# A change to a kernel

A Trainium2 kernel in raw Bass. Each change is traced through the code before it is run; then its result is given, and at the end why.

## The inputs

From the reference program:

~~~python
kernel_name = 'mk_xattn_ffn_d2_seqx_r8_7dc8a7'
~~~

The reference program's inputs, by name, type and shape:

~~~text
x: float32 [4, 256, 256]
itok_BxS_13_99985: int32 [4, 256]
ctx_2048: float32 [4, 256, 256]
itok_BxS_0_1023: int32 [4, 256]
L0_ffn_router_w: float32 [16, 256]
L0_ffn_w_gate: float32 [16, 256, 176]
L0_ffn_w_up: float32 [16, 256, 176]
L0_ffn_w_down: float32 [16, 176, 256]
L0_ffn_sh_gate: float32 [256, 704]
L0_ffn_sh_up: float32 [256, 704]
L0_ffn_sh_down: float32 [704, 256]
L0_ffn_sh_gate_w: float32 [256, 1]
L1_xattn_W_kvc: float32 [256, 64]
L1_xattn_W_dq: float32 [256, 96]
L1_xattn_W_uq: float32 [96, 2048]
L1_xattn_W_qr: float32 [96, 1024]
L1_xattn_W_uk: float32 [64, 2048]
L1_xattn_W_kr: float32 [64, 64]
L1_xattn_W_uv: float32 [64, 2048]
L1_xattn_W_o: float32 [2048, 256]
L1_ffn_w_gate: float32 [1024, 256]
L1_ffn_w_up: float32 [1024, 256]
L1_ffn_w_down: float32 [256, 1024]
~~~

## The kernel

This version passes the check below. Parts that the changes do not touch are left out, as marked.

~~~python
from contextlib import ExitStack
import numpy as np
import concourse.bass as bass
from concourse import mybir
F32 = mybir.dt.float32
F32R = mybir.dt.float32r
BF16 = mybir.dt.bfloat16
I32 = mybir.dt.int32
U32 = mybir.dt.uint32
ALU = mybir.AluOpType
ACT = mybir.ActivationFunctionType
AX_X = mybir.AxisListType.X
P = 128
BANK = 512
B, S, D = 4, 256, 256
N = B * S
NT = N // P
TB = S // P
KD = D // P
HALF = N // 2
# ... lines 21 to 29 left out
H, HD, R, KVC, QC = 16, 128, 64, 64, 96
NPAIR = H // 2
LOOKBACK = 8
NEG = -1e30
SM_SCALE = float(np.float32(1.0) / np.sqrt(np.float32(HD + R)))
FI = 1024
NF = FI // P
# ... lines 37 to 39 left out
K_ID = 0
K_ONE = K_ID + P
# ... lines 42 to 44 left out
K_HAD = K_KEY + S
K_IOTA = K_HAD + P
K_MHALF = K_IOTA + E
K_RND = K_MHALF + NT
K_END = K_RND + 2
def odd(a):
    return bin(a).count("1") % 2 == 1
def build(nc, x_d, tok_d, seg_d, ctxT_d, router_d, gu_d, dn_d, kvc_d, dq_d, uq_d, uk_d, uv_d, qr_d, qrs_d,
# ... lines 53 to 55 left out
    with ctx:
        def sb(name, shape, dt=F32, scope=ctx):
            return scope.enter_context(nc.sbuf_tensor(name, shape, dt))
        def sem(name):
            return ctx.enter_context(nc.semaphore(name))
        bank = [ctx.enter_context(nc.psum_tensor(f"bank{i}", [P, BANK], F32)) for i in range(8)]
        X = sb("X", [P, NT, D])
        const = sb("const", [P, K_END])
        ident = const[:, K_ID:K_ID + P]
        ones = const[:, K_ONE:K_ONE + P]
# ... lines 66 to 68 left out
        had1 = const[:, K_HAD:K_HAD + P]
# ... lines 70 to 73 left out
        nrnd = const[:, K_RND + 1:K_RND + 2]
# ... lines 75 to 83 left out
        hn = sb("hn", [P, 2, D])
# ... lines 85 to 91 left out
        bscale = sb("bscale", [P, 3])
        brec = sb("brec", [P, 3])
        ax, xinv, xrec = [sb(n, [P, NT]) for n in ("ax", "xinv", "xrec")]
# ... lines 95 to 104 left out
        m.update(place(4096,
                       {"wo": ([P, H, D], F32)},
                       {"bits": ([P, 3, 2048], BF16)}))
        m.update(place(2048,
                       {"ctxT": ([P, KD, N], F32)},
                       {"bias": ([P, NT, S], F32)}))
        m.update(place(2 * KD * N,
                       {"H_hi": ([P, KD, N], F32R),
                        "H_lo": ([P, KD, N], F32R)},
                       {"xr": ([P, NT, D], F32)}))
        m.update(place(10240 + 7168,
                       {"aq_hi": ([QC, NPAIR, 2 * P], F32R),
                        "aq_lo": ([QC, NPAIR, 2 * P], F32R),
                        "bq_hi": ([QC, NPAIR, P], F32R),
                        "bq_lo": ([QC, NPAIR, P], F32R),
                        "vo_hi": ([P, NPAIR, D], F32R),
                        "vo_lo": ([P, NPAIR, D], F32R),
# ... lines 122 to 125 left out
                       {"hpB_hi": ([P, NF, HALF], F32R),
                        "hpB_lo": ([P, NF, HALF], F32R)}))
        wo, bits, ctxT, bias, H_hi, H_lo, xr, K_hi, K_lo, V_hi, V_lo = [m[k] for k in (
            "wo bits ctxT bias H_hi H_lo xr K_hi K_lo V_hi V_lo").split()]
# ... lines 130 to 142 left out
            ssum = sb("ssum", [P, 2, 4], F32, late)
            srec = sb("srec", [P, 2, 4], F32, late)
            pT_hi = sb("pT_hi", [P, 2, 2, 2 * S], F32R, late)
            pT_lo = sb("pT_lo", [P, 2, 2, 2 * S], F32R, late)
            o_hi = sb("o_hi", [P, 2, S], F32R, late)
            o_lo = sb("o_lo", [P, 2, S], F32R, late)
        last = ExitStack()
# ... lines 150 to 162 stand in the diff
            fm = sb("fm", [P, NT], F32, last)
            fu = sb("fu", [P, NT], F32, last)
            fi = sb("fi", [P, NT], F32, last)
            fr = sb("fr", [P, NT], F32, last)
            fs = sb("fs", [P, NT], F32, last)
            fo = sb("fo", [P, NT], F32, last)
        gu_raw = sb("gu_raw", [P, 2, 4 * P])
        dn_raw = sb("dn_raw", [P, 2, D])
        first = ExitStack()
        with first:
# ... lines 173 to 177 left out
            qr = sb("qr", [QC, NPAIR, 2 * R], F32, first)
            qrs = sb("qrs", [QC, NPAIR, 2 * R], F32, first)
# ... lines 180 to 187 left out
            with one:
                h1n = sb("h1n", [P, 2, D], F32, one)
                hT_hi = sb("hT_hi", [P, 2, KD, P], F32R, one)
                hT_lo = sb("hT_lo", [P, 2, KD, P], F32R, one)
                asel = sb("asel", [P, 2, D], F32, one)
                asil = sb("asil", [P, 2, D], F32, one)
                gpr = sb("gpr", [P, 2, D], F32, one)
# ... lines 195 to 201 left out
        with moe:
            gu_hi = sb("gu_hi", [P, 2, 4 * P], F32R, moe)
            gu_lo = sb("gu_lo", [P, 2, 4 * P], F32R, moe)
            dn_hi = sb("dn_hi", [P, 2, D], F32R, moe)
            dn_lo = sb("dn_lo", [P, 2, D], F32R, moe)
            sgB = sb("sgB", [P, N], F32, moe)
            combB = sb("combB", [P, 2, N], F32, moe)
            gsil = sb("gsil", [P, 2, HALF], F32, moe)
            gup = sb("gup", [P, 2, HALF], F32, moe)
            hid = sb("hid", [P, 2, HALF], F32, moe)
            hid_hi = sb("hid_hi", [P, 4, HALF], F32R, moe)
            hid_lo = sb("hid_lo", [P, 4, HALF], F32R, moe)
# ... lines 214 to 243 left out
        (ht3_p, ht3_a, ht3_v, qc_p, qc_a, qc_v, ab_p, rot_v, qm_v, qa_g, qh_a, ql_g, s_p, sm_v, nm_v, ex_a, rc_v,
         pn_g, pn_a, pt_p, ph_a, pl_v, o_p, oh_a, ol_v, y_p, x3_v) = [sem(n) for n in (
             "ht3_p ht3_a ht3_v qc_p qc_a qc_v ab_p rot_v qm_v qa_g qh_a ql_g s_p sm_v nm_v ex_a rc_v "
             "pn_g pn_a pt_p ph_a pl_v o_p oh_a ol_v y_p x3_v").split()]
        (had_a, hads_a, xa_v, xi_v, xs_v, xr_v, xt_p, xq_a, dg_v, db_p, db_a, bg_p, bu_p, bt_v, bs_a, bh_v, bhh_a,
         bhl_g, f_p, f1_a, ff_v, fm_v, fsc_v, fr_a, fc_v, ft_p, ft_a, fo_p, x4_v, outd) = [sem(n) for n in (
             "had_a hads_a xa_v xi_v xs_v xr_v xt_p xq_a dg_v db_p db_a bg_p bu_p bt_v bs_a bh_v bhh_a "
             "bhl_g f_p f1_a ff_v fm_v fsc_v fr_a fc_v ft_p ft_a fo_p x4_v outd").split()]
        block = ctx.enter_context(nc.Block())
        PREP = ([("kvT", n) for n in range(2)] + [("K", eo, n, ab) for eo in range(2) for n in range(2) for ab in range(2)]
                + [("V",)] + [("M", n) for n in range(2)] + [("VO", n) for n in range(NPAIR // 2)])
        NPREP = len(PREP)
        VT = 8
        UNITS = 2 * NCH
# ... lines 258 to 265 stand in the diff
            eng.matmul(out, w_hi, m_hi, start=first, stop=False, **kw)
            eng.matmul(out, w_hi, m_lo, start=False, stop=False, **kw)
            return eng.matmul(out, w_lo, m_hi, start=False, stop=last, **kw)
        @block.sync
        def _(sp):
            for i in range(2):
                sp.dma_start(X[:, 4 * i:4 * i + 4, :], x_d[:, 4 * i:4 * i + 4, :]).then_inc(xin[i], 16)
# ... lines 273 to 327 left out
            for t in range(NT):
                sp.wait_ge(x4_v, t + 1)
                sp.dma_start(out_d[t * P:(t + 1) * P, :], X[:, t, :]).then_inc(outd, 16)
            sp.wait_ge(outd, 16 * NT)
        @block.gpsimd
        def _(pool):
# ... lines 334 to 364 left out
            def share01(i):
# ... lines 366 to 369 left out
                pool.tensor_tensor(pr[:, r, 0:2, :], pr[:, r, 0:2, :],
                                   srec[:, r, 0:2].unsqueeze(2).to_broadcast([P, 2, S]), ALU.mult).then_inc(pn_g, 1)
            def q_add(i):
                r = i % 2
                pool.wait_ge(rot_v, i + 1)
                pool.wait_ge(qm_v, i + 1)
# ... lines 376 to 399 left out
            for v in range(2 * NF):
                pool.wait_ge(bhh_a, v + 1)
                n, c = divmod(v, NF)
                pool.tensor_tensor(hp_lo[n][:, c, :], hp[:, v % 2, :], hp_hi[n][:, c, :].bitcast(F32), ALU.subtract
                                   ).then_inc(bhl_g, 1)
        @block.scalar
        def _(act):
# ... lines 407 to 409 left out
            def copy(out, in_):
                return act.activation(out, in_, ACT.Copy)
            for k in range(KD):
                act.wait_ge(ctxin[k], 16)
                copy(ctx_hi[:, k, :], ctxT[:, k, :]).then_inc(cx_a, 1)
            act.wait_ge(tin, 48)
            copy(rw_hi[:, :, :], rw[:, :, :]).then_inc(rw_a, 1)
# ... lines 417 to 433 left out
            def hi_h(t, tp, ta, bk):
                act.wait_ge(tp, t + 1)
                copy(H_hi[:, :, t * P:(t + 1) * P],
                     bk[:, 0:D].rearrange("p (k q) -> p k q", k=KD)).then_inc(ta, 1)
# ... lines 438 to 449 left out
            copy(dq_hi[:, :, :], dq[:, :, :]).then_inc(wsp_a, 1)
            act.wait_ge(wq_in[2], 32)
            copy(aq_hi[:, :, R:3 * R], qr[:, :, :])
            copy(bq_hi[:, :, :], qrs[:, :, :]).then_inc(wsp_a, 1)
            for u, unit in enumerate(PREP):
                b = prep_bank(u)
                if unit[0] == "K":
                    _, eo, n, ab = unit
                    if ab:
                        act.wait_ge(kk_v, 2 * eo + n + 1)
                        copy(K_hi[:, eo, n * HALF:(n + 1) * HALF], kA[:, n, :]).then_inc(kh_a, 1)
                    continue
                act.wait_ge(pps_p, u + 1)
                if unit[0] == "kvT":
                    copy(kvT_hi[:, unit[1] * HALF:(unit[1] + 1) * HALF], b[0:KVC, :]).then_inc(pevac_a, 1)
                if unit[0] == "V":
                    act.wait_ge(vz_v, 1)
                    copy(V_hi[:, :, KVC:2 * KVC], b[:, :].rearrange("p (t c) -> p t c", t=NT)).then_inc(pevac_a, 1)
                if unit[0] == "M":
# ... lines 469 to 471 left out
                    copy(aq_hi[:, js, 3 * R:4 * R], src[:, :, 1, :]).then_inc(pevac_a, 1)
                if unit[0] == "VO":
                    copy(vo_hi[:, 2 * unit[1]:2 * unit[1] + 2, :], b[:, :].rearrange("p (j d) -> p j d", j=2)
                         ).then_inc(pevac_a, 1)
            def hi_gu(c):
# ... lines 477 to 479 left out
                copy(gu_hi[:, c % 2, :], gu_raw[:, c % 2, :]).then_inc(gh_a, 1)
            def hi_dn(c):
# ... lines 482 to 484 left out
                copy(dn_hi[:, c % 2, :], dn_raw[:, c % 2, :]).then_inc(dh_a, 1)
            act.wait_ge(pfree_v, NPREP)
            hi_gu(0)
            for n in range(2):
                act.wait_ge(z_p, n + 1)
                act.activation(sgB[:, n * HALF:(n + 1) * HALF], bank[4 + n][:, :], ACT.Tanh, scale=0.5
# ... lines 491 to 496 left out
            def hi_hid(v):
# ... lines 498 to 500 left out
                copy(hid_hi[:, v % 4, :], hid[:, v % 2, :]).then_inc(hh_a, 1)
            def ternary_round(i):
                act.wait_ge(bsc_v, i + 1)
                act.activation(bw[:, :], bw[:, :], ACT.Identity, bias=rnd[:, :], scale=brec[:, i:i + 1]
                               ).then_inc(bits_a, 1)
            def ternary_end(i):
                act.wait_ge(bc_v, i + 1)
                act.activation(bits[:, i, :], bw[:, :], ACT.Identity, bias=nrnd[:, :]).then_inc(bt_a, 1)
# ... lines 509 to 525 left out
            def hi_q(b_):
                act.wait_ge(qc_p, b_ + 1)
                copy(q_hi[:, b_ * S:(b_ + 1) * S], bank[3][0:QC, 0:S]).then_inc(qc_a, 1)
# ... lines 529 to 532 left out
            def hi_Q(i):
                act.wait_ge(qa_g, 2 * (i + 1))
                if i >= 2:
                    act.wait_ge(s_p, 2 * (i - 1))
                copy(Q_hi[:, i % 2, :], Q[:, i % 2, :]).then_inc(qh_a, 1)
            def exps(i):
# ... lines 539 to 541 left out
                for z in range(4):
                    e = act.activation(pr[:, i % 2, z, :], sc[:, i % 2, z, :], ACT.Exp, bias=nmax[:, i % 2, z:z + 1],
                                       scale=SM_SCALE, accum_out=ssum[:, i % 2, z:z + 1])
                    if z % 2:
                        e.then_inc(ex_a, 1)
            def share23(i):
                act.wait_ge(rc_v, 2 * i + 2)
                for z in range(2, 4):
                    e = act.activation(pr[:, i % 2, z, :], pr[:, i % 2, z, :], ACT.Copy,
                                       scale=srec[:, i % 2, z:z + 1])
                e.then_inc(pn_a, 1)
            def hi_p(i):
                for h in range(2):
                    act.wait_ge(pt_p, 2 * i + h + 1)
                    if i >= 2:
                        act.wait_ge(o_p, i - 1)
                    copy(pT_hi[:, i % 2, h, :], bank[4 + h][:, :]).then_inc(ph_a, 1)
            def hi_o(i):
                act.wait_ge(o_p, i + 1)
# ... lines 561 to 566 stand in the diff
                if 0 <= i - 1 < PAIRS:
                    hi_Q(i - 1)
                if 0 <= i - 3 < PAIRS:
                    exps(i - 3)
# ... lines 571 to 589 stand in the diff
            def hi_b(v):
                n, c = divmod(v, NF)
                act.wait_ge(bh_v, v + 1)
                copy(hp_hi[n][:, c, :], hp[:, v % 2, :]).then_inc(bhh_a, 1)
            def f_copy(t):
                act.wait_ge(f_p, 2 * (t + 1))
                if t >= 2:
                    act.wait_ge(ff_v, 2 * (t - 1))
                copy(f1[:, t % 2, :], bank[5][:, :]).then_inc(f1_a, 1)
            def f_round(t):
                act.wait_ge(fsc_v, t + 1)
                act.activation(F[:, t % 2, :], F[:, t % 2, :], ACT.Identity, bias=rnd[:, :], scale=fs[:, t:t + 1]
                               ).then_inc(fr_a, 1)
            def f_bits(t):
                for z in range(2):
                    act.wait_ge(ft_p, 2 * t + z + 1)
                    if t >= 2:
                        act.wait_ge(fo_p, t - 1)
# ... lines 608 to 625 stand in the diff
                return pe.transpose(out, in_, ident)
            def turn1(t):
                pe.wait_ge(hn_v, t + 1)
                if t >= 1:
                    pe.wait_ge(hT_v, t)
                for k in range(KD):
                    e = turn(bank[0][:, k * P:(k + 1) * P], h1n[:, t % 2, k * P:(k + 1) * P])
                e.then_inc(hT_p, 1)
            def turn2(t):
# ... lines 635 to 637 left out
                for k in range(KD):
                    e = turn(bank[1][:, k * P:(k + 1) * P], gpr[:, t % 2, k * P:(k + 1) * P])
                e.then_inc(gT_p, 1)
            def product1(t, b0, w_hi, w_lo, ready, free, done):
                pe.wait_ge(ready, t + 1)
                for z in range(2):
                    if t >= 1:
                        pe.wait_ge(free, NE0 * (t - 1) + 2 * z + 2)
                    cols = slice(z * BANK, (z + 1) * BANK)
                    for k in range(KD):
                        out = bank[b0 + z][:, :]
                        pe.matmul(out, w_hi[:, t % 2, k, :], ctx_hi[:, k, cols], start=(k == 0), stop=False)
                        pe.matmul(out, w_hi[:, t % 2, k, :], ctx_lo[:, k, cols], start=False, stop=False)
                        e = pe.matmul(out, w_lo[:, t % 2, k, :], ctx_hi[:, k, cols], start=False, stop=(k == KD - 1))
                    e.then_inc(done, 1)
            def turn3(t, ready, free, done, bk):
# ... lines 654 to 656 left out
                for k in range(KD):
                    e = turn(bk[:, k * P:(k + 1) * P], hn[:, t % 2, k * P:(k + 1) * P])
# ... lines 659 to 688 left out
            for u, unit in enumerate(PREP):
# ... lines 690 to 692 left out
                if unit[0] == "kvT":
                    cols = slice(unit[1] * HALF, (unit[1] + 1) * HALF)
                    for k in range(KD):
                        e = split3(pe, b[:, :], kvc_hi[:, k, :], kvc_lo[:, k, :], ctx_hi[:, k, cols],
                                   ctx_lo[:, k, cols], k == 0, k == KD - 1)
                elif unit[0] == "K":
                    _, eo, n, ab = unit
                    pe.wait_ge(kvT_v, n + 1)
                    cols = slice(n * HALF, (n + 1) * HALF)
                    e = split3(pe, b[:, :], kr_hi[:, 2 * eo + ab, :], kr_lo[:, 2 * eo + ab, :], kvT_hi[:, cols],
                               kvT_lo[:, cols], True, True)
                elif unit[0] == "V":
# ... lines 705 to 709 left out
                elif unit[0] == "M":
# ... lines 711 to 721 left out
            def shared_gate(n):
                for k in range(KD):
                    cols = slice(n * HALF, (n + 1) * HALF)
# ... lines 725 to 727 left out
            def gate_up(v):
                c, n = divmod(v, 2)
                pe.wait_ge(gl_g, c + 1)
                cols = slice(n * HALF, (n + 1) * HALF)
# ... lines 732 to 772 left out
            for t in range(NT):
# ... lines 774 to 777 left out
                if t % 2:
                    b_ = t // 2
                    pe.wait_ge(ht3_v, t + 1)
                    if b_ >= 1:
                        pe.wait_ge(qc_v, b_)
                    cols = slice(b_ * S, (b_ + 1) * S)
                    for k in range(KD):
                        e = split3(pe, bank[3][0:QC, 0:S], dq_hi[:, k, :], dq_lo[:, k, :],
                                   H_hi[:, k, cols], H_lo[:, k, cols], k == 0, k == KD - 1)
                    e.then_inc(qc_p, 1)
            pe.wait_ge(qc_v, B)
            pe.wait_ge(x2_v, NT)
            def queries(i):
                b_, j = divmod(i, NPAIR)
                cols = slice(b_ * S, (b_ + 1) * S)
                if i >= 1:
                    pe.wait_ge(qm_v, i)
                for h in range(2):
                    w = slice(h * P, (h + 1) * P)
                    split3(pe, bank[0][:, h * S:(h + 1) * S], aq_hi[:, j, w], aq_lo[:, j, w], q_hi[:, cols],
                           q_lo[:, cols], True, True)
                if i >= 1:
                    pe.wait_ge(rot_v, i)
                split3(pe, bank[1][:, 0:S], bq_hi[:, j, :], bq_lo[:, j, :], q_hi[:, cols], q_lo[:, cols], True, True
                       ).then_inc(ab_p, 1)
            def scores(i):
                b_, r = i // NPAIR, i % 2
                pe.wait_ge(ql_g, i + 1)
                for h in range(2):
                    if i >= 1:
                        pe.wait_ge(sm_v, 4 * (i - 1) + 2 * h + 2)
                    for u in range(TB):
                        w = slice(h * S + u * P, h * S + (u + 1) * P)
                        cols = slice(b_ * S, (b_ + 1) * S)
                        e = split3(pe, bank[2 + h][:, u * S:(u + 1) * S], Q_hi[:, r, w], Q_lo[:, r, w],
                                   K_hi[:, h, cols], K_lo[:, h, cols], True, True)
                    e.then_inc(s_p, 1)
            def turn_p(i):
                for h in range(2):
# ... lines 817 to 819 left out
                    for kc in range(TB):
                        for u in range(TB):
                            e = turn(bank[4 + h][:, kc * S + u * P:kc * S + (u + 1) * P],
                                     pr[:, i % 2, 2 * h + u, kc * P:(kc + 1) * P])
                    e.then_inc(pt_p, 1)
            def values(i):
                b_, r = i // NPAIR, i % 2
                if i >= 1:
                    pe.wait_ge(ol_v, i)
                for h in range(2):
                    pe.wait_ge(pl_v, 2 * i + h + 1)
                    c0 = 0 if h else KVC
                    for kc in range(TB):
                        w = (slice(None), TB * b_ + kc, slice(c0, c0 + P))
                        cols = slice(kc * S, (kc + 1) * S)
                        e = split3(pe, bank[6][:, 0:S], V_hi[w], V_lo[w], pT_hi[:, r, h, cols],
                                   pT_lo[:, r, h, cols], h == 0 and kc == 0, h == 1 and kc == TB - 1)
                e.then_inc(o_p, 1)
            def outputs(i):
                (b_, j), r = divmod(i, NPAIR), i % 2
                pe.wait_ge(ol_v, i + 1)
                if j == 0 and b_ >= 1:
                    pe.wait_ge(x3_v, TB * b_)
                for u in range(TB):
                    w = slice(u * P, (u + 1) * P)
                    e = split3(pe, bank[7][:, u * D:(u + 1) * D], o_hi[:, r, w], o_lo[:, r, w],
# ... lines 846 to 851 stand in the diff
                if i < PAIRS:
                    queries(i)
                if 0 <= i - 2 < PAIRS:
                    scores(i - 2)
                if 0 <= i - 4 < PAIRS:
# ... lines 857 to 884 stand in the diff
                n, x = divmod(t, NT // 2)
                tile = slice(x * P, (x + 1) * P)
                for z in range(2):
                    if t >= 1:
                        pe.wait_ge((ff_v, f1_a)[z], (2 * t, t)[z])
                    for r in range(4):
                        m_ = had[:, r, :, :].rearrange("p q j -> p (q j)")
                        pe.matmul(bank[4 + z][:, :], hp_hi[n][:, 4 * z + r, tile], m_, start=(r == 0), stop=False)
                        e = pe.matmul(bank[4 + z][:, :], hp_lo[n][:, 4 * z + r, tile], m_, start=False, stop=(r == 3))
# ... lines 894 to 925 stand in the diff
            def link(ins):
                links[0] += 1
                ins.then_inc(ch_v, 1)
                dve.wait_ge(ch_v, links[0])
            def lo(out, in_, hi):
                return dve.tensor_tensor(out, in_, hi.bitcast(F32), ALU.subtract)
            def copy(out, in_):
                return dve.tensor_copy(out, in_)
            dve.wait_ge(tin, 48)
            for e_ in range(3):
                link(dve.tensor_scalar(ge[:, e_, :], tok[:, :], float((e_ + 1) * PER_EXPERT), None, ALU.is_ge))
            dve.tensor_scalar(pick[:, 0, :], ge[:, 0, :], -1.0, 1.0, ALU.mult, ALU.add)
            dve.tensor_tensor(pick[:, 1, :], ge[:, 0, :], ge[:, 1, :], ALU.subtract)
            dve.tensor_tensor(pick[:, 2, :], ge[:, 1, :], ge[:, 2, :], ALU.subtract)
            copy(pick[:, 3, :], ge[:, 2, :])
            copy(segf[:, 0, :], seg[:, :])
            link(dve.tensor_scalar(segf[:, 1, :], seg[:, :], float(-LOOKBACK), None, ALU.add))
            def moments(l, t):
                link(dve.bn_stats(stats[:, t, :], X[:, t, :]))
                link(dve.bn_aggr(mv[:, l, t, :], stats[:, t, :]))
            def normal(out, l, t):
                return dve.tensor_scalar(out, X[:, t, :], mv[:, l, t, 0:1], rstd[:, l, t:t + 1], ALU.subtract,
                                         ALU.mult)
# ... lines 949 to 960 left out
            def lo1(t):
                dve.wait_ge(hT_a, t + 1)
                lo(hT_lo[:, t % 2, :, :], bank[0][:, 0:D].rearrange("p (k q) -> p k q", k=KD),
                   hT_hi[:, t % 2, :, :]).then_inc(hT_v, 1)
            def select(t, out, b0, made, done, first_in):
                for e_ in range(NE0):
                    dve.wait_ge(made, 2 * t + e_ // 2 + 1)
                    src = bank[b0 + e_ // 2][:, (e_ % 2) * D:(e_ % 2 + 1) * D]
                    if e_ == 0 and first_in is None:
                        ins = dve.tensor_scalar(out, src, pick[:, 0, t:t + 1], None, ALU.mult)
                    else:
                        ins = dve.scalar_tensor_tensor(out=out, in0=src, scalar=pick[:, e_, t:t + 1], in1=out,
                                                       op0=ALU.mult, op1=ALU.add)
# ... lines 974 to 977 left out
            def gprod(t):
# ... lines 979 to 981 left out
                dve.tensor_tensor(gpr[:, t % 2, :], asil[:, t % 2, :], asel[:, t % 2, :], ALU.mult
                                  ).then_inc(gpr_v, 1)
            def lo2(t):
                dve.wait_ge(gT_a, t + 1)
                lo(gT_lo[:, t % 2, :, :], bank[1][:, 0:D].rearrange("p (k q) -> p k q", k=KD),
                   gT_hi[:, t % 2, :, :]).then_inc(gT_v, 1)
            def x1(t):
                select(t, X[:, t, :], 4, mm2_p, x1_v, X)
# ... lines 990 to 996 left out
            def lo_h(t, ta, tv, bk):
                dve.wait_ge(ta, t + 1)
                tile = slice(t * P, (t + 1) * P)
                lo(H_lo[:, :, tile], bk[:, 0:D].rearrange("p (k q) -> p k q", k=KD),
# ... lines 1001 to 1030 left out
            for u, unit in enumerate(PREP):
                b = prep_bank(u)
                if unit[0] == "K":
# ... lines 1034 to 1042 left out
                    dve.tensor_tensor(dst[:, n, :].rearrange("p (b s) -> p b s", b=2),
                                      b[:, :].rearrange("p (b s) -> p b s", b=2),
                                      table.unsqueeze(1).to_broadcast([P, 2, S]), ALU.mult).then_inc(pfree_v, 1)
                    if ab:
# ... lines 1047 to 1050 left out
                        cols = slice(n * HALF, (n + 1) * HALF)
# ... lines 1052 to 1055 left out
                if unit[0] == "kvT":
                    cols = slice(unit[1] * HALF, (unit[1] + 1) * HALF)
# ... lines 1058 to 1073 left out
            copy(logit[:, :, :], bank[7][:, 0:NT * E].rearrange("p (t e) -> p t e", t=NT)).then_inc(lg_v, 1)
# ... lines 1075 to 1078 left out
            def routing():
# ... lines 1080 to 1098 left out
                dve.tensor_tensor(comb[:, :, :], comb[:, :, :], rsum[:, :].unsqueeze(2).to_broadcast([P, NT, E]),
                                  ALU.mult).then_inc(cmb_v, 1)
            def hidden(v):
# ... lines 1102 to 1106 left out
                if v < 2:
                    dve.wait_ge(sg_a, v + 1)
                    half = sgB[:, v * HALF:(v + 1) * HALF]
                    dve.tensor_scalar(half, half, 0.5, 0.5, ALU.mult, ALU.add).then_inc(sg_v, 1)
# ... lines 1111 to 1127 left out
            def see(t):
                link(dve.tensor_scalar(bias[:, t, :], keyix, segf[:, 0, t:t + 1], NEG, ALU.is_gt, ALU.mult))
                link(dve.tensor_scalar(sbias[:, :], keyix, segf[:, 1, t:t + 1], NEG, ALU.is_lt, ALU.mult))
                dve.tensor_tensor(bias[:, t, :], bias[:, t, :], sbias[:, :], ALU.add).then_inc(bias_v, 1)
                dve.wait_ge(bias_v, t + 1)
            for v in range(UNITS + 1):
                if v == 4:
                    routing()
                if v == VT:
                    for z in range(2):
                        dve.wait_ge(cbt_p, 1)
                        copy(combT[:, z * BANK:(z + 1) * BANK], bank[2 * (v % 2) + z][0:E, :]).then_inc(cbt_v, 1)
# ... lines 1140 to 1148 left out
                if v in (13, 21, 29):
                    i = (v - 13) // 8
                    dve.wait_ge(btot_g, i + 1)
                    link(dve.tensor_scalar(bscale[:, i:i + 1], btot[:, i:i + 1], 1.0 / (FI * D), EPS, ALU.mult,
                                           ALU.max))
                    dve.reciprocal(brec[:, i:i + 1], bscale[:, i:i + 1]).then_inc(bsc_v, 1)
# ... lines 1155 to 1160 left out
            def x2(t):
                dve.wait_ge(down_p, UNITS - 1 + t // (NT // 2))
                link(dve.tensor_tensor(X[:, t, :], X[:, t, :], bank[4 + t // 2][:, (t % 2) * D:(t % 2 + 1) * D],
# ... lines 1164 to 1171 left out
            def lo_q(b_):
                dve.wait_ge(qc_a, b_ + 1)
                cols = slice(b_ * S, (b_ + 1) * S)
                lo(q_lo[:, cols], bank[3][0:QC, 0:S], q_hi[:, cols]).then_inc(qc_v, 1)
# ... lines 1176 to 1186 left out
            def rotate(i):
# ... lines 1188 to 1191 left out
                dve.tensor_tensor(rot[:, r, :], bank[1][:, 0:S], sin1, ALU.mult).then_inc(rot_v, 1)
                dve.tensor_tensor(Q[:, r, :], bank[0][:, :], cos2, ALU.mult).then_inc(qm_v, 1)
            def masked(i, h):
                b_, r = i // NPAIR, i % 2
                if i >= 2:
                    dve.wait_ge(ex_a, 2 * (i - 2) + h + 1)
                dve.wait_ge(s_p, 2 * i + h + 1)
                for u in range(TB):
                    z = 2 * h + u
                    dve.tensor_tensor_reduce(sc[:, r, z, :], bank[2 + h][:, u * S:(u + 1) * S],
                                             bias[:, TB * b_ + u, :], 1.0, -3.0e38, ALU.add, ALU.max,
                                             smax[:, r, z:z + 1]).then_inc(sm_v, 1)
                if h:
                    dve.wait_ge(sm_v, 4 * (i + 1))
                    dve.tensor_scalar(nmax[:, r, :], smax[:, r, :], -SM_SCALE, None, ALU.mult).then_inc(nm_v, 1)
# ... lines 1207 to 1216 left out
            def x3(b_):
                dve.wait_ge(y_p, NPAIR * (b_ + 1))
                for u in range(TB):
                    t = TB * b_ + u
                    dve.tensor_tensor(X[:, t, :], X[:, t, :], bank[7][:, u * D:(u + 1) * D], ALU.add
                                      ).then_inc(x3_v, 1)
            def moments4(t):
                dve.wait_ge(x3_v, t + 1)
                moments(3, t)
                dve.tensor_scalar(vare[:, 3, t:t + 1], mv[:, 3, t, 1:2], EPS, None, ALU.add).then_inc(ln_v, 1)
            def quantise(t):
                dve.wait_ge(ln_p, 1 + 2 * NT + t + 1)
                link(normal(hn[:, t % 2, :], 3, t))
                link(dve.tensor_reduce(ax[:, t:t + 1], hn[:, t % 2, :], AX_X, ALU.max, apply_absolute_value=True))
                link(dve.tensor_scalar(xinv[:, t:t + 1], ax[:, t:t + 1], EPS, 1.0 / QB, ALU.max, ALU.mult))
                link(dve.reciprocal(xrec[:, t:t + 1], xinv[:, t:t + 1]))
# ... lines 1233 to 1239 stand in the diff
                    rotate(i)
                if 0 <= i - 3 < PAIRS:
                    inverse(i - 3, 0)
                    inverse(i - 3, 1)
                if 0 <= i - 2 < PAIRS:
                    masked(i - 2, 0)
                    masked(i - 2, 1)
                if 0 <= i - 4 < PAIRS:
                    lo_o(i - 4)
                if i >= X3_LAG:
# ... lines 1250 to 1279 stand in the diff
                dve.wait_ge(f1_a, t + 1)
                if t >= 2:
                    dve.wait_ge(ft_p, 2 * (t - 1))
# ... lines 1283 to 1288 stand in the diff
                link(dve.tensor_scalar(fi[:, t:t + 1], fm[:, t:t + 1], 1.0 / QB, None, ALU.mult))
                link(dve.reciprocal(fr[:, t:t + 1], fi[:, t:t + 1]))
                dve.tensor_tensor(fs[:, t:t + 1], fr[:, t:t + 1], fu[:, t:t + 1], ALU.mult).then_inc(fsc_v, 1)
            def clip(t):
                dve.wait_ge(fr_a, t + 1)
                dve.tensor_scalar(F[:, t % 2, :], F[:, t % 2, :], ROUND - QB, ROUND + QB - 1.0, ALU.max, ALU.min
                                  ).then_inc(fc_v, 1)
# ... lines 1296 to 1315 stand in the diff
    k[:, K_ONE:K_ONE + P] = 1.0
    half = R // 2
    inv = (np.float32(1.0) / np.float32(10000.0) ** (np.arange(half, dtype=np.float32) / np.float32(half)))
    ang = np.arange(S, dtype=np.float32)[:, None] * inv.astype(np.float32)
    cos, sin = np.cos(ang).T.astype(np.float32), np.sin(ang).T.astype(np.float32)
    cos, sin = np.concatenate([cos, cos]), np.concatenate([-sin, sin])
    k[0:R, K_COS:K_COS + S] = 1.0
# ... lines 1323 to 1325 left out
    k[:, K_SIN:K_SIN + S] = np.concatenate([sin, sin])
    k[:, K_KEY:K_KEY + S] = np.arange(S)
    k[:, K_HAD:K_HAD + P] = [[-1.0 if odd(a & b) else 1.0 for b in range(P)] for a in range(P)]
    k[:, K_IOTA:K_IOTA + E] = np.arange(E)
# ... lines 1330 to 1333 left out
def kernel(x, itok_BxS_13_99985, ctx_2048, itok_BxS_0_1023, L0_ffn_router_w, L0_ffn_w_gate, L0_ffn_w_up,
# ... lines 1335 to 1339 left out
    a = np.asarray
    c = np.ascontiguousarray
# ... lines 1342 to 1346 left out
    def columns(w, shared):
        w, shared = a(w), a(shared)
        pad = np.zeros((D, C_SH * P - I_SH), shared.dtype)
        flat = np.concatenate([shared, pad, w.transpose(1, 0, 2).reshape(D, E * I_MOE)], axis=1)
        return flat.reshape(KD, P, NCH, P).transpose(2, 1, 0, 3)
    gu = np.stack([columns(L0_ffn_w_gate, L0_ffn_sh_gate), columns(L0_ffn_w_up, L0_ffn_sh_up)], axis=2)
    down = a(L0_ffn_sh_down)
    dn = np.concatenate([down, np.zeros((C_SH * P - I_SH, D), down.dtype), a(L0_ffn_w_down).reshape(E * I_MOE, D)])
# ... lines 1355 to 1357 left out
    wo = a(L1_xattn_W_o).reshape(H, HD, D).transpose(1, 0, 2)
    qr = a(L1_xattn_W_qr).reshape(QC, NPAIR, 2, R)
    half = R // 2
    qrs = np.concatenate([qr[..., half:], qr[..., :half]], axis=-1)[:, :, ::-1, :]
    krw = a(L1_xattn_W_kr)
    krs = np.concatenate([krw[:, half:], krw[:, :half]], axis=-1)
    eye, zero = np.eye(KVC, dtype=krw.dtype), np.zeros((KVC, R), krw.dtype)
    kr = np.stack([np.concatenate(z, axis=1) for z in ((eye, krw), (zero, krs), (krw, eye), (krs, zero))], axis=1)
    kvc = np.concatenate([rows(L1_xattn_W_kvc), np.zeros((P, KD, P - KVC), np.float32)], axis=2)
    router = np.concatenate([a(L0_ffn_router_w).T, np.tile(a(L0_ffn_sh_gate_w), (1, P))], axis=1)
    bits = np.stack([rows(a(L1_ffn_w_gate).T).reshape(P, 2048), rows(a(L1_ffn_w_up).T).reshape(P, 2048),
                     rows(a(L1_ffn_w_down).T).reshape(P, 2048)])
    arrays = {
        "x": a(x).reshape(NT, P, D).transpose(1, 0, 2), "tok": by_token(itok_BxS_13_99985),
        "seg": by_token(itok_BxS_0_1023), "ctxT": rows(a(ctx_2048).reshape(N, D).T),
        "router": rows(router), "gate_up": gu.reshape(NCH, P, 4 * P), "down": dn.reshape(NCH, P, D),
        "kvc": kvc, "dq": rows(L1_xattn_W_dq), "uq": uq, "uk": uk, "uv": uv, "qr": qr.reshape(QC, NPAIR, 2 * R),
        "qrs": qrs.reshape(QC, NPAIR, 2 * R), "kr": kr, "wo": wo, "bits": bits, "consts": constants(),
# ... lines 1376 to 1380 left out
    out = nc.dram_tensor("out_dram", (N, D), F32, kind="ExternalOutput").ap()
    build(nc, *args, out)
    r = run_bass_kernel_spmd(nc, [arrays], core_ids=[0])
    return r.results[0]["out_dram"].reshape(B, S, D)
~~~

## The check

Each version is built for the chip and then run in the instruction-level simulator with its race detector on. The run must end, and the outputs must be finite and agree with the reference within bounds. A version can fail by a data race, a semaphore race, a deadlock, NaN or inf, wrong values, a read of memory that it has not written, or a refusal by the build. The simulator fills memory that was never written with NaN and refuses most reads of bytes that still belong to an earlier tile. The race detector takes semaphore waits and drains, with what follows from them, as order. Queue order serves between TensorE's matmuls and transposes, except in the row-tile case below; on another engine it does not order a compute instruction's write after an earlier compute instruction's read, whatever the distance. It also counts as data races, when nothing orders them, two engines on one PSUM bank and 32-partition quadrant, reads included; two matmuls from different row tiles of one tiling mode into one bank and quadrant; and two Pool instructions in which different Q7 cores both read or both write the same 16 partitions, the cores being counted from each operand's start partition. A wait on an engine's compute instruction covers its earlier compute instructions. Most reads of SBUF or PSUM bytes last written under another tensor's name are refused, padding included.

## Change 1, to the kernel above

~~~diff
--- before.py
+++ after.py
@@ -150,13 +150,13 @@
         with last:
             xqT = sb("xqT", [P, KD, N], BF16, last)
             invB = sb("invB", [P, N], F32, last)
+            diag = sb("diag", [P, 2, P], F32, last)
+            had = sb("had", [P, 4, 4, P], F32R, last)
             gt = sb("gt", [P, 2, BANK], F32, last)
-            diag = gt[:, :, 0:P]
             gsl = sb("gsl", [P, 2, BANK], F32, last)
             hp = sb("hp", [P, 2, BANK], F32, last)
             hp_hi = [sb("hpA_hi", [P, NF, HALF], F32R, last), m["hpB_hi"]]
             hp_lo = [sb("hpA_lo", [P, NF, HALF], F32R, last), m["hpB_lo"]]
-            had = sb("had", [P, 4, 4, P], F32R, last)
             f1 = sb("f1", [P, 2, BANK], F32, last)
             F = sb("F", [P, 2, FI], F32, last)
             fqT = sb("fqT", [P, 2, NF, P], BF16, last)
@@ -258,8 +258,20 @@
         PAIRS = B * NPAIR
         X3_LAG = NPAIR - 1 + 6
         SLOTS = X3_LAG + (B - 1) * NPAIR + 2
-        TRANS = [NF + 1 + 2 * t for t in range(NT // 2)] + [2 * NF + 1 + t for t in range(NT // 2)]
-        LAST_SLOTS = TRANS[-1] + 4
+        TURN_SLOT = {PAIRS + 1 + t // 2: (t - t % 2, t - t % 2 + 1) for t in range(NT - TB)}
+        HAD_SLOT = PAIRS + 3
+        LATE_TURN = 3
+        AHEAD = NF + 2
+        def units_after(t):
+            return [v for v in range(AHEAD + 2 * t, AHEAD + 2 * t + 2) if v < 2 * NF]
+        def unit_bank(v, g):
+            return 2 * (v % 3 if v < NF else v % 2) + g
+        def last_in_bank(v):
+            return max((w for w in range(v) if unit_bank(w, 0) == unit_bank(v, 0)), default=None)
+        def x_bank(t):
+            return t % 2 if t < NT - TB else 6 + t % 2
+        def final_bank(t):
+            return 6 if t < TB else t % 2
         def prep_bank(u):
             return bank[2 + u % 4]
         def split3(eng, out, w_hi, w_lo, m_hi, m_lo, first, last, **kw):
@@ -561,6 +573,18 @@
                 if i >= 2:
                     act.wait_ge(y_p, i - 1)
                 copy(o_hi[:, i % 2, :], bank[6][:, 0:S]).then_inc(oh_a, 1)
+            def signs():
+                act.wait_ge(s_p, 2 * PAIRS)
+                for r in range(4):
+                    for q in range(4):
+                        e = act.activation(had[:, r, q, :], had1, ACT.Copy, scale=-1.0 if odd(r & q) else 1.0)
+                e.then_inc(had_a, 1)
+            def bits_x(t):
+                bk = bank[x_bank(t)]
+                act.wait_ge(xt_p, t + 1)
+                act.activation(xqT[:, :, t * P:(t + 1) * P], bk[:, 0:D].rearrange("p (k q) -> p k q", k=KD),
+                               ACT.Identity, bias=nrnd[:, :]).then_inc(xq_a, 1)
+                copy(invB[:, t * P:(t + 1) * P], bk[:, D:D + P]).then_inc(xq_a, 1)
             for i in range(SLOTS):
                 if 0 <= i - 4 < PAIRS:
                     hi_p(i - 4)
@@ -571,19 +595,10 @@
                     share23(i - 3)
                 if 0 <= i - 4 < PAIRS:
                     hi_o(i - 4)
-            act.wait_ge(x3_v, NT)
-            sign = [[odd(r & q) for q in range(4)] for r in range(4)]
-            for r in range(4):
-                for q in range(4):
-                    e = act.activation(had[:, r, q, :], had1, ACT.Copy, scale=-1.0 if sign[r][q] else 1.0)
-            e.then_inc(had_a, 1)
-            for t in range(NT):
-                act.wait_ge(xt_p, t + 1)
-                act.activation(xqT[:, :, t * P:(t + 1) * P],
-                               bank[t % 2][:, 0:D].rearrange("p (k q) -> p k q", k=KD), ACT.Identity,
-                               bias=nrnd[:, :]).then_inc(xq_a, 1)
-                act.wait_ge(db_p, t + 1)
-                copy(invB[:, t * P:(t + 1) * P], bank[2 + t % 2][:, 0:P]).then_inc(db_a, 1)
+                for t in TURN_SLOT.get(i, ()):
+                    bits_x(t)
+                if i == HAD_SLOT:
+                    signs()
             def silu_b(v):
                 act.wait_ge(bt_v, v + 1)
                 act.activation(gsl[:, v % 2, :], gt[:, v % 2, :], ACT.Silu, scale=bscale[:, 0:1]).then_inc(bs_a, 1)
@@ -608,18 +623,25 @@
                     act.activation(fqT[:, t % 2, 4 * z:4 * z + 4, :],
                                    bank[6 + z][:, :].rearrange("p (c q) -> p c q", c=4), ACT.Identity,
                                    bias=nrnd[:, :]).then_inc(ft_a, 1)
-            for z in range(LAST_SLOTS):
-                if z < 2 * NF:
-                    silu_b(z)
-                if 1 <= z <= 2 * NF:
-                    hi_b(z - 1)
-                for t in range(NT):
-                    if z == TRANS[t]:
-                        f_copy(t)
-                    if z == TRANS[t] + 1:
-                        f_round(t)
-                    if z == TRANS[t] + 2:
-                        f_bits(t)
+            silu_b(0)
+            for v in range(1, AHEAD):
+                silu_b(v)
+                hi_b(v - 1)
+                if v == LATE_TURN:
+                    for t in range(NT - TB, NT):
+                        bits_x(t)
+            hi_b(AHEAD - 1)
+            for t in range(NT + 1):
+                if t < NT:
+                    f_copy(t)
+                if t >= 1:
+                    f_bits(t - 1)
+                if t < NT:
+                    f_round(t)
+                for v in units_after(t):
+                    silu_b(v)
+                for v in units_after(t):
+                    hi_b(v)
         @block.tensor
         def _(pe):
             def turn(out, in_):
@@ -846,6 +868,18 @@
                                vo_hi[:, j, :], vo_lo[:, j, :], j == 0 and u == 0, j == NPAIR - 1,
                                skip_group_check=True)
                 e.then_inc(y_p, 1)
+            def turn_x(t):
+                bk = bank[x_bank(t)]
+                pe.wait_ge(xr_v, t + 1)
+                pe.wait_ge(dg_v, t + 1)
+                if t < TB:
+                    pe.wait_ge(qm_v, PAIRS)
+                    pe.wait_ge(rot_v, PAIRS)
+                elif t < NT - TB:
+                    pe.wait_ge(xq_a, 2 * (t - 1))
+                for k in range(KD):
+                    turn(bk[:, k * P:(k + 1) * P], xr[:, t, k * P:(k + 1) * P])
+                pe.matmul(bk[:, D:D + P], ones, diag[:, t % 2, :], start=True, stop=True).then_inc(xt_p, 1)
             for i in range(SLOTS):
                 if 0 <= i - 4 < PAIRS:
                     turn_p(i - 4)
@@ -857,28 +891,19 @@
                     values(i - 4)
                 if 0 <= i - 5 < PAIRS:
                     outputs(i - 5)
-            for t in range(NT):
-                pe.wait_ge(xr_v, t + 1)
-                if t >= 2:
-                    pe.wait_ge(xq_a, t - 1)
-                for k in range(KD):
-                    e = turn(bank[t % 2][:, k * P:(k + 1) * P], xr[:, t, k * P:(k + 1) * P])
-                e.then_inc(xt_p, 1)
-                pe.wait_ge(dg_v, t + 1)
-                if t >= 2:
-                    pe.wait_ge(db_a, t - 1)
-                pe.matmul(bank[2 + t % 2][:, 0:P], ones, diag[:, t % 2, :], start=True, stop=True).then_inc(db_p, 1)
-            pe.wait_ge(xq_a, NT)
-            pe.wait_ge(db_a, NT)
+                for t in TURN_SLOT.get(i, ()):
+                    turn_x(t)
             def products(v):
                 n, c = divmod(v, NF)
                 cols = slice(n * HALF, (n + 1) * HALF)
+                before = last_in_bank(v)
+                pe.wait_ge(xq_a, NT * (n + 1))
                 for g in range(2):
-                    if v >= 2:
-                        pe.wait_ge((bt_v, bh_v)[g], v - 1)
+                    if before is not None:
+                        pe.wait_ge((bt_v, bh_v)[g], before + 1)
                     for k in range(KD):
                         w = slice(k * FI + c * P, k * FI + (c + 1) * P)
-                        e = pe.matmul(bank[2 * (v % 2) + g][:, :], bits[:, g, w], xqT[:, k, cols], start=(k == 0),
+                        e = pe.matmul(bank[unit_bank(v, g)][:, :], bits[:, g, w], xqT[:, k, cols], start=(k == 0),
                                       stop=(k == KD - 1))
                     e.then_inc((bg_p, bu_p)[g], 1)
             def transform(t):
@@ -894,32 +919,44 @@
                     e.then_inc(f_p, 1)
             def turn_f(t):
                 pe.wait_ge(fc_v, t + 1)
+                if 1 <= t <= TB:
+                    pe.wait_ge(x4_v, t)
                 for z in range(2):
                     if t >= 1:
-                        pe.wait_ge((x4_v, ft_a)[z], (t, 2 * t)[z])
+                        pe.wait_ge(ft_a, 2 * t + z - 1)
                     for c in range(4):
                         e = turn(bank[6 + z][:, c * P:(c + 1) * P], F[:, t % 2, (4 * z + c) * P:(4 * z + c + 1) * P])
                     e.then_inc(ft_p, 1)
             def final(t):
                 pe.wait_ge(ft_a, 2 * (t + 1))
+                if TB <= t < 2 * TB:
+                    pe.wait_ge(bt_v, 2 * NF)
+                    pe.wait_ge(bh_v, 2 * NF)
+                elif t >= 2 * TB:
+                    pe.wait_ge(x4_v, t - 1)
                 for c in range(NF):
-                    e = pe.matmul(bank[6][:, 0:D], fqT[:, t % 2, c, :], bits[:, 2, c * D:(c + 1) * D],
+                    e = pe.matmul(bank[final_bank(t)][:, 0:D], fqT[:, t % 2, c, :], bits[:, 2, c * D:(c + 1) * D],
                                   start=(c == 0), stop=(c == NF - 1))
                 e.then_inc(fo_p, 1)
+            for v in range(AHEAD):
+                if v == LATE_TURN:
+                    for t in range(NT - TB, NT):
+                        turn_x(t)
+                products(v)
             pe.wait_ge(had_a, 1)
-            for z in range(LAST_SLOTS):
-                if z < 2 * NF:
-                    products(z)
-                for t in range(NT):
-                    if z == TRANS[t] + 2:
-                        final(t)
-                for t in range(NT):
-                    if z == TRANS[t]:
-                        pe.wait_ge(bhl_g, NF * (t // (NT // 2) + 1))
-                        transform(t)
-                for t in range(NT):
-                    if z == TRANS[t] + 1:
-                        turn_f(t)
+            pe.wait_ge(xq_a, 2 * NT)
+            for t in range(NT + 2):
+                if t < NT:
+                    pe.wait_ge(bhl_g, NF * (t // (NT // 2) + 1))
+                    transform(t)
+                if t >= 2:
+                    final(t - 2)
+                for v in units_after(t)[:1]:
+                    products(v)
+                if 1 <= t <= NT:
+                    turn_f(t - 1)
+                for v in units_after(t)[1:]:
+                    products(v)
         @block.vector
         def _(dve):
             links = [0]
@@ -1233,7 +1270,11 @@
                 link(dve.tensor_scalar(xr[:, t, :], hn[:, t % 2, :], xrec[:, t:t + 1], ROUND, ALU.mult, ALU.add))
                 dve.tensor_scalar(xr[:, t, :], xr[:, t, :], ROUND - QB, ROUND + QB - 1.0, ALU.max, ALU.min
                                   ).then_inc(xr_v, 1)
-            for i in range(SLOTS + 2):
+            def diagonal(t):
+                if t >= 2:
+                    dve.wait_ge(xt_p, t - 1)
+                dve.tensor_scalar(diag[:, t % 2, :], ident, xinv[:, t:t + 1], None, ALU.mult).then_inc(dg_v, 1)
+            for i in range(X3_LAG + NPAIR * (B - 1) + 1):
                 if 0 <= i - 4 < PAIRS:
                     lo_p(i - 4)
                 if i < PAIRS:
@@ -1250,30 +1291,26 @@
                     b_, w = divmod(i - X3_LAG, NPAIR)
                     if w == 0:
                         x3(b_)
-                    if w in (0, 1):
+                    if w in (0, 1) and b_ < B - 1:
                         moments4(TB * b_ + w)
                     if w in (2, 3):
                         quantise(TB * b_ + w - 2)
-            for t in range(NT):
-                if t >= 2:
-                    dve.wait_ge(db_p, t - 1)
-                dve.tensor_scalar(diag[:, t % 2, :], ident, xinv[:, t:t + 1], None, ALU.mult).then_inc(dg_v, 1)
-            link(dve.tensor_scalar(fu[:, :], xinv[:, :], bscale[:, 1:2], float(1.0 / np.sqrt(FI)), ALU.mult,
-                                   ALU.mult))
+                for t in TURN_SLOT.get(i, ()):
+                    diagonal(t)
             def gate_b(v):
                 n, c = divmod(v, NF)
                 dve.wait_ge(bg_p, v + 1)
-                dve.wait_ge(db_a, NT)
+                dve.wait_ge(xq_a, NT * (n + 1))
                 if v >= 2:
                     dve.wait_ge(bs_a, v - 1)
-                dve.tensor_tensor(gt[:, v % 2, :], bank[2 * (v % 2)][:, :], invB[:, n * HALF:(n + 1) * HALF],
+                dve.tensor_tensor(gt[:, v % 2, :], bank[unit_bank(v, 0)][:, :], invB[:, n * HALF:(n + 1) * HALF],
                                   ALU.mult).then_inc(bt_v, 1)
             def up_b(v):
                 dve.wait_ge(bu_p, v + 1)
                 dve.wait_ge(bs_a, v + 1)
                 if v >= 2:
                     dve.wait_ge(bhl_g, v - 1)
-                dve.tensor_tensor(hp[:, v % 2, :], gsl[:, v % 2, :], bank[2 * (v % 2) + 1][:, :], ALU.mult
+                dve.tensor_tensor(hp[:, v % 2, :], gsl[:, v % 2, :], bank[unit_bank(v, 1)][:, :], ALU.mult
                                   ).then_inc(bh_v, 1)
             def butterfly(t):
                 r = t % 2
@@ -1283,6 +1320,8 @@
                 for z, op in enumerate((ALU.add, ALU.subtract)):
                     ins = dve.tensor_tensor(F[:, r, z * BANK:(z + 1) * BANK], bank[4][:, :], f1[:, r, :], op)
                     ins.then_inc(ff_v, 1)
+            def feature_scale(t):
+                r = t % 2
                 dve.wait_ge(ff_v, 2 * (t + 1))
                 link(dve.tensor_reduce(fm[:, t:t + 1], F[:, r, :], AX_X, ALU.max, apply_absolute_value=True))
                 link(dve.tensor_scalar(fm[:, t:t + 1], fm[:, t:t + 1], fu[:, t:t + 1], EPS, ALU.mult, ALU.max))
@@ -1296,20 +1335,35 @@
             def x4(t):
                 link(dve.tensor_scalar(fo[:, t:t + 1], fi[:, t:t + 1], bscale[:, 2:3], None, ALU.mult))
                 dve.wait_ge(fo_p, t + 1)
-                dve.scalar_tensor_tensor(out=X[:, t, :], in0=bank[6][:, 0:D], scalar=fo[:, t:t + 1],
+                dve.scalar_tensor_tensor(out=X[:, t, :], in0=bank[final_bank(t)][:, 0:D], scalar=fo[:, t:t + 1],
                                          in1=X[:, t, :], op0=ALU.mult, op1=ALU.add).then_inc(x4_v, 1)
-            for z in range(LAST_SLOTS):
-                if z < 2 * NF:
-                    gate_b(z)
-                if 1 <= z <= 2 * NF:
-                    up_b(z - 1)
-                for t in range(NT):
-                    if z == TRANS[t] + 2:
-                        x4(t)
-                    if z == TRANS[t] + 1:
-                        clip(t)
-                    if z == TRANS[t]:
-                        butterfly(t)
+            last_tiles = range(NT - TB, NT)
+            for t in last_tiles:
+                moments4(t)
+            for t in last_tiles:
+                quantise(t)
+            for t in last_tiles:
+                diagonal(t)
+            link(dve.tensor_scalar(fu[:, :], xinv[:, :], bscale[:, 1:2], float(1.0 / np.sqrt(FI)), ALU.mult,
+                                   ALU.mult))
+            gate_b(0)
+            for v in range(1, AHEAD):
+                gate_b(v)
+                up_b(v - 1)
+            up_b(AHEAD - 1)
+            for t in range(NT + 2):
+                if t < NT:
+                    butterfly(t)
+                if t >= 2:
+                    x4(t - 2)
+                if t < NT:
+                    feature_scale(t)
+                for v in units_after(t):
+                    gate_b(v)
+                if t < NT:
+                    clip(t)
+                for v in units_after(t):
+                    up_b(v)
 def constants():
     k = np.zeros((P, K_END), np.float32)
     k[:, K_ID:K_ID + P] = np.eye(P)
~~~

### Trace

1. The hunks, in order.
 - `diag` becomes its own tensor [P,2,P] (1 KiB per partition) and `had` moves forward.
 - `TURN_SLOT`, `AHEAD`, `unit_bank`, `x_bank` and `final_bank` replace `TRANS` and `LAST_SLOTS`.
 - ACT gains `signs` and `bits_x` (writes xqT and invB, reads `x_bank`, `xq_a` +2 per tile). Both move into the slot loop.
 - The late ACT loop is reordered around `AHEAD`.
 - PE gains `turn_x`, called in slots. `products` gets new waits and banks, and `turn_f`, `final` and the last loop change.
 - DVE gains `diagonal`, with a shorter slot loop. The last two tiles move behind it, `butterfly` is split, and the late loop is reordered.

2. Constants: NT=8, TB=2, NPAIR=8, PAIRS=32, NF=8, X3_LAG=13, SLOTS=39.
 - TURN_SLOT is {33:(0,1), 34:(2,3), 35:(4,5)}. HAD_SLOT is 35. AHEAD is 10.
 - `units_after` gives (10,11), (12,13), (14,15), then nothing.
 - Unit banks: v=0 has 0,1; v=1 has 2,3; v=2 has 4,5; v=3 has 0,1 again; v=8 has 0,1.
 - `x_bank`: tiles 0 to 5 use banks 0,1,0,1,0,1; tiles 6,7 use banks 6,7.

3. Space and aliases. xqT (4096 bytes), invB (4096), diag (1024) and had (8192) fill the first 17408 bytes of `last`. They are now written while the attention's `late` tensors are still live. Can they overwrite `sc` or `pr`? The start of `late` is in lines left out, so the overlap cannot be formed. Where these bytes are Q data, `signs` waits `s_p` 64, and DVE's `masked(31)` waits the same before `diagonal(0)`. That question stays open and carries no weight.

4. DVE slot loop: i runs 0 to 37. `lo_o(31)` is at slot 35 and `x3(3)` at slot 37, so no pair is lost. `quantise` for tiles 0 to 5 falls in slots 15,16,23,24,31,32, ahead of `diagonal` in 33 to 35. Tiles 6 and 7 get `moments4`, `quantise` and `diagonal` after the loop, once each.

5. `turn_x` for tiles 0 and 1 overwrites banks 0 and 1 after `queries(31)`. Could DVE still be reading them? `pe.wait_ge(qm_v, PAIRS)` and the `rot_v` wait cover both products in `rotate`. For tile 2 the wait is `xq_a` 2, which means tile 0 was read out by both ACT instructions. Tile 3 waits 4, tile 4 waits 6, tile 5 waits 8. Each value matches the previous user of its own bank.

6. `diag` reuse: `diagonal(2)` waits `xt_p` 1, and that increment sits on the matmul that reads diag slot 0. Tile 3 waits 2. The order of `diagonal`, `turn_x` and `bits_x` is the same on the three queues, so slots 33 to 35 form no cycle.

7. Tiles 6 and 7 go to banks 6 and 7 with no bank wait of their own. `xr_v` 7 comes from `quantise(6)`, which follows `x3(3)` on DVE, the last reader of bank 7. It also follows `lo_o(31)`. `hi_o(31)` reads bank 6 before the `oh_a` value that `lo_o` presumably needs; that line is left out.

8. `products(0)` is PE's first new write after the slot loop. It writes bank 0 for g=0 and bank 1 for g=1. `last_in_bank(0)` is None, so neither `bt_v` nor `bh_v` is waited on. The only wait is `pe.wait_ge(xq_a, NT * (n + 1))` = 8. `bits_x` increments `xq_a` twice per tile, so 8 means that tiles 0 to 3 are done. Tiles 4 and 5 also live in banks 0 and 1, and their reads end at 10 and 12. Is there another wait that covers them?

9. PE between `turn_x(5)` and `products(0)`: slot 36 runs only `outputs(31)`, and slots 37 and 38 run nothing.
 - `outputs(31)` waits `ol_v` 32. With j=7 the `x3_v` wait is skipped.
 - `ol_v` 32 comes from `lo_o(31)`, which DVE issues in slot 35 before `diagonal(4)`.
 - `bits_x(4)` needs `xt_p` 5, so `turn_x(4)`, so `dg_v` 5, so `diagonal(4)`. It therefore comes later than `lo_o(31)`, and `ol_v` 32 cannot imply it.
 - `turn_x(5)` itself waits `xq_a` 8 only, and the late `turn_x(6)` stands at v=3, behind `products(0)`.

10. So in ACT slot 35 `bits_x(4)` reads `bank[0][:, 0:D]` and then `bank[0][:, D:D+P]`, while PE may be writing all 512 columns of bank 0 for unit 0. Tile 5 and bank 1 stand the same way for g=1. The Trainium skill's PSUM page says that the hardware neither arbitrates nor stalls when two engines touch one bank and quadrant together, and that software must guard by bank. Nothing printed orders the ACT read before the PE write. The old `pe.wait_ge(xq_a, NT)` and `pe.wait_ge(db_a, NT)` before the products did exactly that, and both were removed.

11. Remaining places.
 - Banks 2 to 5 for units 1 and 2: `values(31)` waited `pl_v` 64, after `masked(31)` on DVE.
 - `products(3)` waits `bt_v` 1 and `bh_v` 1. `products(8)` has before=6, so 7. `products(10)` has before=8, so 9.
 - `gate_b` waits `xq_a` 8 for half 0 and 16 for half 1, matching the invB columns it reads.
 - `transform(0)` reuses banks 4 and 5, last held by unit 5; `bhl_g` 8 implies that `gate_b(5)` and `up_b(5)` are done.
 - `final(2)` takes bank 0 after `bt_v` 16 and `bh_v` 16. `final(4)` waits `x4_v` 3.

12. Late loop cycle check. At PE iteration 2, `transform(2)` precedes `final(0)`, which needs `ft_a` 2 from ACT iteration 1. `turn_f(1)` then needs `x4_v` 1 from DVE iteration 2, whose `butterfly(2)` needs only `transform(2)` and `f_copy(2)`. `turn_f(2)` needs `x4_v` 2, given by `x4(1)` in DVE iteration 3 after `final(1)`. No cycle appears.

13. Weighing: the unordered pair of steps 8 to 10 exists on every schedule, since no chain of waits joins the two accesses. Overwritten tile data would be its consequence in values, but a detector that works from order should report the race first. The overlay of step 3 is merely unknown. The forecast is a data race on PSUM bank 0 between `bits_x(4)` and `products(0)`.

Verdict before the run: it fails with a data race (chance of passing: 4 in 100).

### Result

The version failed with a data race.

~~~text
PsumBankConflict: PSUM bank conflict (core 0): Activation READ(bank0) and the earlier PE WRITE(bank0) both use PSUM bank 0, partitions 0-31, and nothing orders them: the earlier instruction is PE instruction #3332 and engine Activation is only synchronized with PE instructions through #3321.
Prior Instruction I-6632 :  PE Matmult out=[dt.float32@bank0_set:[[512, 128], [1, 512]]] in=[dt.bfloat16@xqT_set+1024:[[2048, 128], [1, 512]], dt.bfloat16@bits_set+1024:[[6144, 128], [1, 128]]] start_tensor_calc=False stop_tensor_calc=True tile_size=(128, 128) tile_position=(0, 0)  update:S[bg_p]++1
Current Instruction I-2251 : ACT Activation wait:S[xt_p]>=5 out=[dt.bfloat16@xqT_set+512:[[2048, 128], [1024, 2], [1, 128]]] in=[dt.float32@bank0_set:[[512, 128], [1, 256]], dt.float32@const_set+1433:[[1434, 128], [1, 1]], 1, 0] func=ActivationFunctionType.Identity  update:S[xq_a]++1
~~~

## Trying a fix

Steps 8 to 10 found it: the PE matmul #3332 with `bg_p` is `products(0)` at g=0, k=1, and the Activation waiting `xt_p` 5 is `bits_x(4)`. Unit 0 must wait for `xq_a` 12, which also guards tile 5 in bank 1.

~~~diff
--- before.py
+++ after.py
@@ -898,5 +898,5 @@
                 cols = slice(n * HALF, (n + 1) * HALF)
                 before = last_in_bank(v)
-                pe.wait_ge(xq_a, NT * (n + 1))
+                pe.wait_ge(xq_a, (2 * (NT - TB), 2 * NT)[n])
                 for g in range(2):
                     if before is not None:
~~~

Value 12 puts both reads of tiles 4 and 5 before `products(0)` writes banks 0 and 1; half 1 still waits 16. ACT reaches 12 in slot 35, before `silu_b(0)`, and `turn_x(5)` precedes the wait on PE, so no cycle arises. No space is added. The remaining risk is a hidden second fault, chiefly where `had` and the late arrays overlay attention tensors whose placement is left out. Chance of passing: 86 in 100.

The patched version passed the check.

The run confirms that the wait of 12 clears the reported conflict and that no second fault shows under this check; the patched version was not run on a chip. The patch cures the fault and keeps the early start of unit 0, before the turns of tiles 6 and 7. It asks a little more than bank 0 needs: a wait inside the `g` loop, 10 for bank 0 and 12 for bank 1, would let the first matmuls go ahead of tile 5's readout.

## Why change 1 failed

Before a matmul writes a PSUM bank, waits must put it after the last access of ScalarE or VectorE to the same bank and quadrant, and not only after the writes of the `xqT` columns that the matmul reads. The rule comes from the PSUM page of the Trainium skill, as step 10 says. Before the change, the two full-count waits after the tile loop covered every reader.

A chip would be exposed too: by the same page the hardware raises `PSUM_COLLISION` and corrupts colliding reads. Even without a same-cycle hit, tile 4's data can be overwritten.

The trace in hindsight. The race was predicted down to the pair of instructions. Steps 8 to 10 decided it, and they hold. Step 12 is wrong in one word: `butterfly(2)` does not need "only" `transform(2)` and `f_copy(2)`, since it also waits `ft_p` 2. That value comes from `turn_f(0)`, which PE issues before `transform(2)`, so no cycle follows. Step 9 names only the `xq_a` 8 wait of `turn_x(5)`, which also waits `xr_v` 6 and `dg_v` 6; `diagonal(5)` waits `xt_p` 4, so neither covers `bits_x(4)`. Recounted: 39 slots, DVE slots 0 to 37, units (10,11), (12,13), (14,15), and waits of 1, 7 and 9 for units 3, 8 and 10 all hold.

Step 3 rested on left-out lines for the start of `late`, and step 7 on the `oh_a` wait inside `lo_o`. The patched version keeps the placement of `diag` and `had` and the turns of tiles 6 and 7, so under this check those doubts raise no fault.

To carry over. When a change merges or moves semaphore increments and reuses PSUM banks, recount what the wait value now means, and check that the waits cover the last access of another engine to each bank and quadrant that the next matmul writes, not only the data it reads.
